# A change to a kernel

A Trainium2 kernel in Tile for eight cores. Each change is traced through the code before it is run; then its result is given, and at the end why.

## The inputs

From the reference program:

~~~python
kernel_name = 'mk_perceiver_d1_seqx_r4_9ce5fa'
~~~

The reference program's inputs, by name, type and shape, before any split over the cores:

~~~text
x: bfloat16 [2, 256, 256]
ctx_1024: bfloat16 [2, 4096, 256]
L0_xattn_Wq: bfloat16 [256, 1024]
L0_xattn_bq: bfloat16 [1024]
L0_xattn_Wk: bfloat16 [256, 1024]
L0_xattn_bk: bfloat16 [1024]
L0_xattn_Wv: bfloat16 [256, 1024]
L0_xattn_bv: bfloat16 [1024]
L0_xattn_Wo: bfloat16 [1024, 256]
L0_xattn_bo: bfloat16 [256]
L0_attn_W_q: bfloat16 [256, 256]
L0_attn_W_k: bfloat16 [256, 256]
L0_attn_W_v: bfloat16 [256, 256]
L0_attn_W_o: bfloat16 [256, 256]
L0_attn_W_down_kv: bfloat16 [256, 64]
L0_attn_W_up_k: bfloat16 [64, 256]
L0_attn_W_up_v: bfloat16 [64, 256]
L0_ffn_w_gate: bfloat16 [704, 256]
L0_ffn_w_up: bfloat16 [704, 256]
L0_ffn_w_down: bfloat16 [256, 704]
~~~

## The kernel

This version passes the check below.

~~~python
import numpy as np
import concourse.bass as bass
from concourse import mybir
BF = mybir.dt.bfloat16
F32 = mybir.dt.float32
I32 = mybir.dt.int32
ACTF = mybir.ActivationFunctionType
ALU = mybir.AluOpType
AX = mybir.AxisListType
PE = mybir.EngineType.PE
ALL8 = [list(range(8))]
B = ("core_a",)
def input_shard_spec():
    four = ("core_b", "hbm")
    eight = ("core_a", "core_b", "hbm")
    return {
        "x": ("core_a", None, None),
        "ctx_1024": ("core_a", None, None),
        "L0_xattn_Wq": (None, four),
        "L0_xattn_Wk": (None, four),
        "L0_xattn_Wv": (None, four),
        "L0_xattn_bq": (four,),
        "L0_xattn_bk": (four,),
        "L0_xattn_bv": (four,),
        "L0_ffn_w_gate": (eight, None),
        "L0_ffn_w_up": (eight, None),
        "L0_ffn_w_down": (eight, None),
    }
def kernel(tc, ins, outs):
    nc = tc.nc
    x = ins["x"][0]
    ctx = ins["ctx_1024"][0]
    out = outs[0]
    pid_sp = nc.sync.partition_id()
    own_sp = (pid_sp & 3) * 64
    pid_v = nc.vector.partition_id()
    own_v = nc.s_assert_within((pid_v & 3) * 64, 0, 192)
    grp_v = nc.s_assert_within(pid_v & 4, 0, 4)
    pid_t = nc.tensor.partition_id()
    own_t = nc.s_assert_within((pid_t & 3) * 64, 0, 192)
    grp_t = nc.s_assert_within(pid_t & 4, 0, 4)
    t = np.arange(256, dtype=np.float32)
    dec = np.exp(-0.01 * np.abs(t[:, None] - t[None, :])).astype(np.float32) / 16.0
    dec = dec.reshape(2, 128, 4, 64).transpose(2, 1, 0, 3)
    dec_d = nc.inline_tensor(np.ascontiguousarray(dec.reshape(4 * 128, 128)), name="decay_tab")
    hm = (np.arange(128)[:, None] // 16 % 2 == np.arange(2)[None, :]).astype(np.float32)
    hm_d = nc.inline_tensor(np.ascontiguousarray(hm), name="headmask_tab")
    with (
        tc.sbuf_pool(name="sb", bufs=1) as sb,
        tc.sbuf_pool(name="wk", bufs=3) as wk,
        tc.psum_pool(name="psc", bufs=2) as psc,
        tc.psum_pool(name="ppj", bufs=2) as ppj,
        tc.psum_pool(name="pav", bufs=2) as pav,
    ):
        def T(shape, dt, name):
            return sb.tile(shape, dt, name=name)
        warm = T([128, 512], BF, "warm")
        nc.vector.memset(warm[:], 0.0)
        ones = T([1, 128], BF, "ones")
        nc.vector.memset(ones[:], 1.0)
        eps = T([128, 1], F32, "eps")
        nc.vector.memset(eps[:], 1e-5)
        ident = T([128, 128], BF, "ident")
        nc.gpsimd.memset(ident[:], 1.0)
        nc.gpsimd.affine_select(out=ident[:], in_=ident[:], pattern=[[-1, 128]], compare_op=ALU.is_equal, fill=0.0, base=0, channel_multiplier=1)
        vext = T([128, 2, 32, 130], BF, "vext")
        for e in range(2):
            nc.gpsimd.memset(vext[:, :, :, 65 * e + 64 : 65 * e + 65], 1.0)
        v2 = T([128, 2, 16, 17], BF, "v2")
        nc.gpsimd.memset(v2[:, :, :, 16:17], 1.0)
        def load_kp(name, src, eng):
            tl = T([128, 2, 256], BF, name)
            eng.dma_start(out=tl[:], in_=src.rearrange("(k p) n -> p k n", p=128))
            return tl
        nc.scalar.preload_act_table_set("natural_log_exp_and_others")
        x_sb = load_kp("x_sb", x, nc.sync)
        w_k = load_kp("w_k", ins["L0_xattn_Wk"], nc.scalar)
        w_v = load_kp("w_v", ins["L0_xattn_Wv"], nc.scalar)
        wq = load_kp("wq", ins["L0_xattn_Wq"], nc.scalar)
        cxT = [T([128, 2, 512], BF, f"cxT{i}") for i in range(8)]
        for i in range(8):
            nc.sync.dma_start_transpose(cxT[i][:], ctx[512 * i : 512 * i + 512, :])
        bq = T([128, 2], BF, "bq")
        bv = T([128, 2], BF, "bv")
        with nc.allow_non_contiguous_dma(reason="small"):
            nc.gpsimd.dma_start(out=bq[:], in_=ins["L0_xattn_bq"].rearrange("(k p) -> p k", p=128))
            nc.gpsimd.dma_start(out=bv[:], in_=ins["L0_xattn_bv"].rearrange("(k p) -> p k", p=128))
        wf = T([88, 3, 256], BF, "wf")
        nc.gpsimd.dma_start(out=wf[:, 0, :], in_=ins["L0_ffn_w_gate"][:, :])
        nc.gpsimd.dma_start(out=wf[:, 1, :], in_=ins["L0_ffn_w_up"][:, :])
        nc.gpsimd.dma_start(out=wf[:, 2, :], in_=ins["L0_ffn_w_down"][:, :].flatten().rearrange("(p f) -> p f", p=88))
        ak = load_kp("ak", ins["L0_attn_W_k"], nc.sync)
        av_ = load_kp("av_", ins["L0_attn_W_v"], nc.sync)
        adn = T([128, 2, 64], BF, "adn")
        nc.sync.dma_start(out=adn[:], in_=ins["L0_attn_W_down_kv"].rearrange("(k p) n -> p k n", p=128))
        auk = T([64, 256], BF, "auk")
        nc.sync.dma_start(out=auk[:], in_=ins["L0_attn_W_up_k"][:, :])
        auv = T([64, 256], BF, "auv")
        nc.sync.dma_start(out=auv[:], in_=ins["L0_attn_W_up_v"][:, :])
        wo = T([128, 8, 256], BF, "wo")
        nc.sync.dma_start(out=wo[:], in_=ins["L0_xattn_Wo"].rearrange("(k p) n -> p k n", p=128))
        bo = T([1, 256], BF, "bo")
        nc.sync.dma_start(out=bo[:], in_=ins["L0_xattn_bo"][:].unsqueeze(0))
        x_own = T([64, 256], BF, "x_own")
        nc.sync.dma_start(out=x_own[:], in_=x[bass.ds(own_sp, 64), :])
        dect = T([128, 2, 64], F32, "dect")
        nc.sync.dma_start(out=dect[:], in_=dec_d[bass.ds(own_sp * 2, 128), :].rearrange("p (t q) -> p t q", t=2))
        hmask = T([128, 2], F32, "hmask")
        nc.sync.dma_start(out=hmask[:], in_=hm_d[:, :])
        aq = load_kp("aq", ins["L0_attn_W_q"], nc.sync)
        ao = load_kp("ao", ins["L0_attn_W_o"], nc.sync)
        def stats2(src, name):
            st = wk.tile([128, 2, 6], F32, name=name + "_st")
            mv = wk.tile([128, 2, 2], F32, name=name + "_mv")
            rs = wk.tile([128, 2], F32, name=name + "_rs")
            for i in range(2):
                nc.vector.bn_stats(out=st[:, i], in_=src(i))
                nc.vector.bn_aggr(out=mv[:, i], in_=st[:, i])
            nc.scalar.activation(rs[:], mv[:, :, 1], ACTF.Ln, bias=eps[:])
            nc.scalar.activation(rs[:], rs[:], ACTF.Exp, scale=-0.5)
            return mv, rs
        def layernorm(dst, src, n, name):
            st = wk.tile([128, 6], F32, name=name + "_st")
            mv = wk.tile([128, 2], F32, name=name + "_mv")
            rs = wk.tile([128, 1], F32, name=name + "_rs")
            nc.vector.bn_stats(out=st[:n], in_=src)
            nc.vector.bn_aggr(out=mv[:n], in_=st[:n])
            nc.scalar.activation(rs[:n], mv[:n, 1:2], ACTF.Ln, bias=eps[:n])
            nc.scalar.activation(rs[:n], rs[:n], ACTF.Exp, scale=-0.5)
            nc.vector.tensor_scalar(dst, src, mv[:n, 0:1], rs[:n, 0:1], ALU.subtract, ALU.mult)
        kT = [T([128, 32, 128], BF, f"kT{p}") for p in range(2)]
        def evac(eng, dst, src):
            if eng is nc.scalar:
                eng.copy(dst, src)
            else:
                eng.tensor_copy(dst, src)
        R = [slice(0, 64), slice(64, 128)]
        def kproj(p, i, eng=None):
            pt = ppj.tile([128, 512], F32, name="ps_k", tag="pj")
            for k in range(2):
                nc.tensor.matmul(pt[:], w_k[:, k, 128 * p : 128 * p + 128], cxT[i][:, k, :], start=(k == 0), stop=(k == 1))
            evac(eng or nc.vector, kT[p][:, 4 * i : 4 * i + 4, :].rearrange("p t k -> p (t k)"), pt[:])
        def vproj(p, i, eng=None):
            pt = ppj.tile([128, 4, 128], F32, name="ps_v", tag="pj")
            for t in range(4):
                for k in range(2):
                    nc.tensor.matmul(pt[:, t, :], cxT[i][:, k, 128 * t : 128 * t + 128], w_v[:, k, 128 * p : 128 * p + 128], start=(k == 0), stop=(k == 1))
            dst = vext[:, p, 4 * i : 4 * i + 4, :].rearrange("p s (h d) -> p s h d", h=2)[:, :, :, 0:64]
            evac(eng or nc.vector, dst, pt[:].rearrange("p t (h d) -> p t h d", h=2))
        pex = {}
        def scores(p, s):
            pt = psc.tile([128, 2, 2, 256], F32, name="ps_s", tag="sc")
            for k in range(2):
                for e in range(2):
                    nc.tensor.matmul(pt[:, e, k, :], kT[p][R[e], 2 * s + k, :], qT[R[e], p, :], start=True, stop=True)
            ex = wk.tile([128, 2, 2, 256], BF, name="ex", tag="ex", bufs=4)
            nc.scalar.activation(ex[:], pt[:], ACTF.Exp)
            pex[(p, s)] = ex
        acc = {}
        def avmm(p, s):
            if s == 0:
                acc[p] = pav.tile([128, 2, 2, 65], F32, name="acc", tag="acc")
            ex = pex.pop((p, s))
            for k in range(2):
                for e in range(2):
                    for qt in range(2):
                        nc.tensor.matmul(acc[p][:, qt, e, :], ex[:, e, k, 128 * qt : 128 * qt + 128], vext[:, p, 2 * s + k, 65 * e : 65 * e + 65],
                                         start=(s == 0 and k == 0 and e == 0 and qt == 0), stop=(s == 15 and k == 1), skip_group_check=True)
        oTm = [T([128, 256], BF, f"oTm{p}") for p in range(2)]
        onorm = {}
        def normalize(p):
            rec = wk.tile([128, 2, 2, 1], F32, name="orec")
            on = wk.tile([128, 2, 2, 64], BF, name="on")
            a = acc[p]
            nc.vector.reciprocal(rec[:], a[:, :, :, 64:65])
            nc.vector.tensor_tensor(on[:], a[:, :, :, 0:64], rec[:].broadcast_to([128, 2, 2, 64]), ALU.mult)
            onorm[p] = on
        def transpose_o(p):
            on = onorm[p]
            po = (psc if p else ppj).tile([128, 2, 128], BF, name="ps_o", tag="sc" if p else "pj")
            for qt in range(2):
                nc.tensor.transpose(po[:, qt, :], on[:, qt].rearrange("p e d -> p (e d)"), ident[:])
            nc.vector.tensor_scalar(oTm[p][:], po[:].rearrange("p t q -> p (t q)"), bvf[:, p : p + 1], None, ALU.add)
        oTe = [T([128, 8, 256], BF, f"oTe{p}") for p in range(2)]
        def exchange(p):
            with tc.collective(replica_groups=ALL8, shared_outs=[oTe[p][:]], sems=1) as cc:
                (recv,) = cc.sems
                inc = cc.remote_dma_broadcast_einops(oTe[p][:], oTm[p][:], remote_sem=recv, repeat="R p f -> S p R f")
                cc.wait_inc(recv, inc, acquire=[oTe[p][:]])
        p1 = None
        pX = None
        def own_rows(lhsT, rhs, first):
            nc.tensor.matmul(pX[0:64, :], lhsT, rhs, start=first, stop=False, skip_group_check=True)
            for h in range(2):
                nc.tensor.matmul(pX[64:128, 128 * h : 128 * h + 128], lhsT, rhs[:, 128 - 128 * h : 256 - 128 * h], start=first and h == 0, stop=False, skip_group_check=True)
        def x1_begin():
            for i in range(2):
                nc.tensor.matmul(p1[i][:], ident[:], x_sb[:, i, :], start=True, stop=False, skip_group_check=True)
                nc.tensor.matmul(p1[i][:], ones[:, :], bo[:], start=False, stop=False, skip_group_check=True)
        def x1_pair(p):
            for i in range(2):
                for c in range(4):
                    nc.tensor.matmul(p1[i][:], oTe[p][:, bass.ds(grp_t + c, 1), 128 * i : 128 * i + 128].rearrange("p a q -> p (a q)"), wo[:, 2 * c + p, :],
                                     start=False, stop=(p == 1 and c == 3), skip_group_check=True)
        def own_begin():
            own_rows(ident[:64, :64], x_own[:], True)
            own_rows(ones[:, :64], bo[:], False)
        oT_own = [T([128, 4, 64], BF, f"oT_own{p}") for p in range(2)]
        def own_slice(p):
            nc.vector.tensor_copy(oT_own[p][:], oTe[p][:, bass.ds(grp_v, 4), bass.ds(own_v, 64)])
        def own_pair(p):
            for c in range(4):
                own_rows(oT_own[p][:, c, :], wo[:, 2 * c + p, :], False)
        def fp4(dst, src, n, nb, w, eng2, name):
            am = w.tile([128, nb], F32, name=name + "_am")
            sc = w.tile([128, nb], F32, name=name + "_sc")
            iv = w.tile([128, nb], F32, name=name + "_iv")
            xq = w.tile([128, nb, 16], F32, name=name + "_x")
            m = w.tile([128, nb, 16], F32, name=name + "_m")
            nc.vector.tensor_reduce(out=am[:n], in_=src, axis=AX.X, op=ALU.max, apply_absolute_value=True)
            yield
            nc.vector.tensor_scalar(sc[:n], am[:n], 1.0 / 6.0, 1e-12, ALU.mult, ALU.max)
            nc.vector.reciprocal(iv[:n], sc[:n])
            nc.vector.tensor_scalar(iv[:n], iv[:n], 1.0 - 2.0**-22, None, ALU.mult)
            eng2.tensor_tensor(xq[:n], src, iv[:n].unsqueeze(2).broadcast_to([n, nb, 16]), ALU.mult)
            yield
            yield
            yield
            nc.vector.tensor_scalar(m[:n].bitcast(I32), xq[:n].bitcast(I32), 0x7F800000, None, ALU.bitwise_and)
            yield
            nc.vector.tensor_scalar(m[:n], m[:n], 1.0, 1.5 * 2.0**22, ALU.max, ALU.mult)
            eng2.tensor_tensor(xq[:n], xq[:n], m[:n], ALU.add)
            eng2.tensor_tensor(xq[:n], xq[:n], m[:n], ALU.subtract)
            eng2.tensor_tensor(dst, xq[:n], sc[:n].unsqueeze(2).broadcast_to([n, nb, 16]), ALU.mult)
            yield
        wfq = T([88, 3, 256], BF, "wfq")
        dn_d = nc.dram_tensor("dn_scratch", [88, 256], BF, kind="Internal")
        wdq = T([32, 704], BF, "wdq")
        wTm = T([128, 544], BF, "wTm")
        nc.gpsimd.memset(wTm[:], 0.0)
        wTe = T([128, 8, 544], BF, "wTe")
        CH = [(0, 128), (128, 128), (352, 128), (480, 128), (256, 96), (608, 96)]
        def quant_weights():
            yield from fp4(wfq[:].rearrange("p a (b s) -> p (a b) s", s=16), wf[:].rearrange("p a (b s) -> p (a b) s", s=16), 88, 48, sb, nc.gpsimd, "wq4")
            nc.sync.dma_start(out=dn_d[:, :], in_=wfq[:, 2, :])
            nc.sync.dma_start(out=wdq[:], in_=dn_d[:, :].flatten().rearrange("(p f) -> p f", p=32))
        def ffn_weights():
            pt = ppj.tile([128, 544], BF, name="ps_w", tag="pj")
            for a in range(2):
                for k in range(2):
                    c0 = (2 * a + k) * 88
                    nc.tensor.transpose(pt[:, c0 : c0 + 88], wfq[:, a, 128 * k : 128 * k + 128], ident[:88, :88])
            for n, (i0, sz) in enumerate(CH):
                nc.tensor.transpose(pt[:sz, 352 + 32 * n : 384 + 32 * n], wdq[:, i0 : i0 + sz], ident[:32, :32])
            nc.vector.tensor_copy(wTm[:, 0:480], pt[:, 0:480])
            nc.vector.tensor_copy(wTm[0:96, 480:544], pt[0:96, 480:544])
            with tc.collective(replica_groups=ALL8, shared_outs=[wTe[:]], sems=1) as cc:
                (recv,) = cc.sems
                inc = cc.remote_dma_broadcast_einops(wTe[:], wTm[:], remote_sem=recv, repeat="R p f -> S p R f")
                cc.wait_inc(recv, inc, acquire=[wTe[:]])
        kk = T([128, 2, 256], BF, "kk")
        vv = T([128, 2, 256], BF, "vv")
        sT = T([128, 2, 256], BF, "sT")
        aT = T([64, 256], BF, "aT")
        lw = [None]
        def latent1_mm():
            lw[0] = psc.tile([128, 2, 512], F32, name="ps_l", tag="sc")
            pt = lw[0][:, 0].rearrange("p (j n) -> p j n", j=2)
            for j in range(2):
                for i in range(2):
                    nc.tensor.matmul(pt[:, j, 128 * i : 128 * i + 128], ak[:, i, 128 * j : 128 * j + 128], ident[:], start=True, stop=False, skip_group_check=True)
                    nc.tensor.matmul(pt[:, j, 128 * i : 128 * i + 128], av_[:, i, 128 * j : 128 * j + 128], ident[:], start=False, stop=True, skip_group_check=True)
        def latent1_ev():
            nc.scalar.copy(sT[:].rearrange("p j n -> p (j n)"), lw[0][:, 0])
        def latent2():
            pt2 = lw[0][0:64, 1, 0:256]
            for j in range(2):
                nc.tensor.matmul(pt2, adn[:, j, :], sT[:, j, :], start=(j == 0), stop=(j == 1))
            nc.scalar.copy(aT[:], pt2)
        def latent3():
            pt3 = psc.tile([128, 2, 512], F32, name="ps_l3", tag="sc")
            for n, (dst, up) in enumerate(((kk, auk), (vv, auv))):
                for i in range(2):
                    nc.tensor.matmul(pt3[:, n, 256 * i : 256 * i + 256], aT[:, 128 * i : 128 * i + 128], up[:], start=True, stop=True)
                evac(nc.scalar if n else nc.vector, dst[:].rearrange("p j n -> p (j n)"), pt3[:, n])
        def keep_warm(n):
            wp = psc.tile([128, 512], F32, name="ps_warm", tag="sc")
            for _ in range(n):
                nc.tensor.matmul(wp[:], warm[:, 0:128], warm[:], start=True, stop=True)
        xn = T([128, 2, 256], BF, "xn")
        xnT = T([128, 2, 256], BF, "xnT")
        bq8 = T([128, 2], F32, "bq8")
        bvf = T([128, 2], F32, "bvf")
        qT = T([128, 2, 256], BF, "qT")
        units = [(f, p, i) for p in range(2) for i in range(8) for f in (kproj, vproj)]
        def unit(n, eng=None):
            if n < 32:
                f, p, i = units[n]
                f(p, i, eng)
        with tc.manual_schedule(engines={PE, mybir.EngineType.Pool, mybir.EngineType.DVE, mybir.EngineType.Activation}):
            wps = psc.tile([128, 512], F32, name="ps_warm", tag="sc")
            for _ in range(8):
                nc.tensor.matmul(wps[:], warm[:, 0:128], warm[:], start=True, stop=True)
            mv, rs = stats2(lambda i: x_sb[:, i, :], "ln1")
            for i in range(2):
                nc.vector.tensor_scalar(xn[:, i, :], x_sb[:, i, :], mv[:, i, 0:1], rs[:, i : i + 1], ALU.subtract, ALU.mult)
            unit(0, nc.scalar)
            unit(1, nc.scalar)
            ps = psc.tile([128, 2, 256], BF, name="ps_xt", tag="sc")
            for i in range(2):
                for k in range(2):
                    nc.tensor.transpose(ps[:, k, 128 * i : 128 * i + 128], xn[:, i, 128 * k : 128 * k + 128], ident[:])
            nc.vector.tensor_copy(xnT[:], ps[:])
            nc.vector.tensor_scalar(bq8[:], bq[:], 0.125, None, ALU.mult)
            unit(2, nc.scalar)
            psq = psc.tile([128, 2, 256], F32, name="ps_q", tag="sc")
            for p in range(2):
                for k in range(2):
                    nc.tensor.matmul(psq[:, p, :], wq[:, k, 128 * p : 128 * p + 128], xnT[:, k, :], start=(k == 0), stop=(k == 1))
            nc.scalar.activation(qT[:, 0, :], psq[:, 0, :], ACTF.Identity, bias=bq8[:, 0:1], scale=0.125)
            nc.vector.tensor_scalar(qT[:, 1, :], psq[:, 1, :], 0.125, bq8[:, 1:2], ALU.mult, ALU.add)
            unit(3)
            unit(4)
            nc.vector.tensor_copy(bvf[:], bv[:])
            bg = quant_weights()
            for b in range(16):
                for n in (2 * b, 2 * b + 1):
                    scores(*divmod(n, 16))
                for n in (2 * b - 2, 2 * b - 1):
                    if n >= 0:
                        avmm(*divmod(n, 16))
                if b == 8:
                    normalize(0)
                unit(2 * b + 5)
                unit(2 * b + 6)
                if b == 9:
                    transpose_o(0)
                    exchange(0)
                if b >= 1:
                    next(bg, None)
                    next(bg, None)
                if b == 11:
                    ffn_weights()
                if b == 13:
                    own_slice(0)
                if b == 14:
                    p1 = [ppj.tile([128, 256], F32, name=f"ps_x1{i}", tag="pj") for i in range(2)]
                    x1_begin()
                if b == 15:
                    x1_pair(0)
            avmm(1, 14)
            avmm(1, 15)
            normalize(1)
            latent1_mm()
            latent1_ev()
            pX = pav.tile([128, 256], F32, name="ps_own", tag="acc")
            own_begin()
            transpose_o(1)
            exchange(1)
            latent2()
            own_pair(0)
            latent3()
            own_slice(1)
            x1_pair(1)
            mv, rs = stats2(lambda i: p1[i][:], "ln2")
            own_pair(1)
            xn1 = T([128, 2, 256], BF, "xn1")
            xn1T = T([128, 2, 256], BF, "xn1T")
            nmr = wk.tile([128, 1], F32, name="nmr")
            nc.vector.tensor_scalar(nmr[:], mv[:, 1, 0:1], rs[:, 1:2], -1.0, ALU.mult, ALU.mult)
            nc.vector.tensor_scalar(xn1[:, 0, :], p1[0][:], mv[:, 0, 0:1], rs[:, 0:1], ALU.subtract, ALU.mult)
            nc.scalar.activation(xn1[:, 1, :], p1[1][:], ACTF.Identity, bias=nmr[:], scale=rs[:, 1:2])
            pst = psc.tile([128, 2, 1024], BF, name="ps_xt1", tag="sc")
            for i in range(2):
                for k in range(2):
                    nc.tensor.transpose(pst[:, k, 128 * i : 128 * i + 128], xn1[:, i, 128 * k : 128 * k + 128], ident[:])
            nc.vector.tensor_copy(xn1T[:, 0], pst[:, 0, 0:256])
            nc.scalar.copy(xn1T[:, 1], pst[:, 1, 0:256])
            pq = pav.tile([128, 2, 64], F32, name="ps_q2", tag="acc")
            for m in range(2):
                for k in range(2):
                    nc.tensor.matmul(pq[:, m, :], aq[:, k, 128 * m : 128 * m + 128], xn1T[:, k, bass.ds(own_t, 64)], start=(k == 0), stop=(k == 1))
            qb = T([128, 2, 2, 64], BF, "qb")
            nc.vector.tensor_tensor(qb[:], pq[:].unsqueeze(2).broadcast_to([128, 2, 2, 64]), hmask[:].unsqueeze(1).unsqueeze(3).broadcast_to([128, 2, 2, 64]), ALU.mult)
            krT = T([128, 2, 256], BF, "krT")
            pk = [ppj.tile([128, 256], F32, name=f"ps_kr{m}", tag="pj") for m in range(2)]
            for m in range(2):
                for k in range(2):
                    nc.tensor.matmul(pk[m][:], kk[:, k, 128 * m : 128 * m + 128], xn1T[:, k, :], start=(k == 0), stop=(k == 1))
            nc.scalar.copy(krT[:, 0], pk[0][:])
            nc.vector.tensor_copy(krT[:, 1], pk[1][:])
            pv = ppj.tile([128, 2, 256], F32, name="ps_vr", tag="pj")
            for kt in range(2):
                for k in range(2):
                    nc.tensor.matmul(pv[:, kt, :], xn1T[:, k, 128 * kt : 128 * kt + 128], vv[:, k, :], start=(k == 0), stop=(k == 1))
            nc.scalar.copy(v2[:, :, :, 0:16], pv[:].rearrange("p t (h d) -> p t h d", h=16))
            ss = [psc.tile([128, 2, 2, 256], F32, name="ps_sa", tag="sc"), psc.tile([128, 2, 2, 256], F32, name="ps_sb", tag="sc")]
            for kt in range(2):
                for m in range(2):
                    for r in range(4):
                        rr = slice(32 * r, 32 * r + 32)
                        nc.tensor.matmul(ss[r // 2][:, r % 2, kt, 128 * m : 128 * m + 128], krT[rr, m, 128 * kt : 128 * kt + 128], qb[rr, m].rearrange("p a q -> p (a q)"), start=True, stop=True)
            e2 = T([128, 2, 2, 2, 2, 2, 64], BF, "e2")
            po2 = ppj.tile([128, 8, 17], F32, name="ps_o2", tag="pj")
            for g in range(2):
                for kt in range(2):
                    sd = wk.tile([128, 2, 4, 64], F32, name="sd", tag="sd", bufs=4)
                    nc.vector.tensor_tensor(sd[:], ss[g][:, :, kt, :].rearrange("p r (a q) -> p r a q", a=4), dect[:, kt, :].unsqueeze(1).unsqueeze(1).broadcast_to([128, 2, 4, 64]), ALU.mult)
                    nc.scalar.activation(e2[:, g, kt].rearrange("p r m a q -> p r (m a) q"), sd[:], ACTF.Exp)
                    for j in range(4):
                        for m in range(2):
                            pr = 4 * g + j
                            nc.tensor.matmul(po2[64 * m : 64 * m + 64, pr, :], e2[:, g, kt, j // 2, m, j % 2, :], v2[:, kt, 8 * m + pr, :],
                                             start=(g == 0 and kt == 0 and j == 0), stop=(kt == 1), skip_group_check=True)
            flag = T([1, 1], I32, "flag")
            nc.vector.memset(flag[:], 0)
            o2n = T([128, 8, 16], BF, "o2n")
            rc2 = T([128, 8, 1], F32, "rc2")
            nc.vector.reciprocal(rc2[:], po2[:, :, 16:17])
            nc.vector.tensor_tensor(o2n[:], po2[:, :, 0:16], rc2[:].broadcast_to([128, 8, 16]), ALU.mult)
            pt2 = ppj.tile([128, 128], BF, name="ps_t2", tag="pj")
            nc.tensor.transpose(pt2[:], o2n[:].rearrange("p a d -> p (a d)"), ident[:])
            o2T = T([128, 128], BF, "o2T")
            nc.vector.tensor_copy(o2T[:], pt2[:])
            for m in range(2):
                own_rows(o2T[:, 64 * m : 64 * m + 64], ao[:, m, :], False)
            DL = 2.0**-21
            KR = 1.5 * 2.0**22
            def round_fp4(dst, y, rs_, bsc, nb, name):
                iv = wk.tile([128, nb], F32, name=name + "_iv")
                sc = wk.tile([128, nb], F32, name=name + "_sc")
                n = wk.tile([128, nb, 16], F32, name=name + "_n")
                c = wk.tile([128, nb, 16], F32, name=name + "_c")
                bc = [128, nb, 16]
                nc.vector.reciprocal(iv[:], bsc)
                if rs_ is None:
                    nc.vector.tensor_tensor(n[:], y, iv[:].unsqueeze(2).broadcast_to(bc), ALU.mult)
                else:
                    nc.vector.scalar_tensor_tensor(n[:], y, rs_, iv[:].unsqueeze(2).broadcast_to(bc), ALU.mult, ALU.mult)
                nc.vector.tensor_scalar(sc[:], bsc, 1.0 - DL, None, ALU.mult)
                nc.vector.tensor_scalar(c[:].bitcast(I32), n[:].bitcast(I32), 0x7F800000, None, ALU.bitwise_and)
                nc.vector.tensor_scalar(c[:], c[:], 1.0, KR, ALU.max, ALU.mult)
                nc.vector.tensor_tensor(n[:], n[:], c[:], ALU.add)
                nc.vector.tensor_tensor(n[:], n[:], c[:], ALU.subtract)
                nc.vector.tensor_tensor(dst, n[:], sc[:].unsqueeze(2).broadcast_to(bc), ALU.mult)
            st3 = wk.tile([128, 6], F32, name="st3")
            mv3 = wk.tile([128, 2], F32, name="mv3")
            rs3 = wk.tile([128, 1], F32, name="rs3")
            rc3 = wk.tile([128, 1], F32, name="rc3")
            y3 = wk.tile([128, 8, 16], F32, name="y3")
            am3 = wk.tile([128, 8], F32, name="am3")
            b3 = wk.tile([128, 8], F32, name="b3")
            nc.vector.bn_stats(out=st3[:], in_=pX[:])
            nc.vector.bn_aggr(out=mv3[:], in_=st3[:])
            nc.scalar.activation(rs3[:], mv3[:, 1:2], ACTF.Ln, bias=eps[:])
            nc.scalar.activation(rs3[:], rs3[:], ACTF.Exp, scale=-0.5)
            nc.scalar.activation(rc3[:], rs3[:], ACTF.Copy, scale=1.0 / (6.0 * (1.0 - DL)))
            nc.scalar.preload_act_table_set("silu_and_others")
            nc.vector.tensor_scalar(y3[:], pX[:, 0:128].rearrange("p (b s) -> p b s", s=16), mv3[:, 0:1], None, ALU.subtract)
            nc.vector.tensor_reduce(out=am3[:], in_=y3[:], axis=AX.X, op=ALU.max, apply_absolute_value=True)
            nc.vector.tensor_scalar(b3[:], am3[:], rc3[:, 0:1], 1e-12 / (1.0 - DL), ALU.mult, ALU.max)
            xq = T([128, 8, 16], BF, "xq")
            round_fp4(xq[:], y3[:], rs3[:, 0:1], b3[:], 8, "xq4")
            ptx = ppj.tile([128, 128], BF, name="ps_xq", tag="pj")
            nc.tensor.transpose(ptx[:], xq[:].rearrange("p b s -> p (b s)"), ident[:])
            xqT = T([128, 2, 64], BF, "xqT")
            nc.vector.tensor_copy(xqT[:].rearrange("p h r -> p (h r)"), ptx[:])
            pg = psc.tile([128, 2, 512], F32, name="ps_gu", tag="sc")
            for a in range(2):
                for k in range(2):
                    for h in range(2):
                        nc.tensor.matmul(pg[64 * h : 64 * h + 64, a, 0:352].rearrange("p (r i) -> p r i", r=4), xqT[:, k, :],
                                         wTe[:, 4 * h : 4 * h + 4, (2 * a + k) * 88 : (2 * a + k) * 88 + 88],
                                         start=(k == 0), stop=(k == 1), skip_group_check=True)
            sg = T([128, 352], F32, "sg")
            nc.scalar.activation(sg[:], pg[:, 0, 0:352], ACTF.Silu)
            hh = T([128, 22, 16], F32, "hh")
            nc.vector.tensor_tensor(hh[:].rearrange("p b s -> p (b s)"), pg[:, 1, 0:352], sg[:], ALU.mult)
            amh = wk.tile([128, 22], F32, name="amh")
            bh = wk.tile([128, 22], F32, name="bh")
            nc.vector.tensor_reduce(out=amh[:], in_=hh[:], axis=AX.X, op=ALU.max, apply_absolute_value=True)
            nc.vector.tensor_scalar(bh[:], amh[:], 1.0 / (6.0 * (1.0 - DL)), 1e-12 / (1.0 - DL), ALU.mult, ALU.max)
            hq = T([128, 22, 16], BF, "hq")
            round_fp4(hq[:], hh[:], None, bh[:], 22, "hq4")
            hqf = hq[:].rearrange("p b s -> p (b s)")
            pth = [ppj.tile([128, 2, 128], BF, name="ps_h0", tag="pj"), ppj.tile([128, 2, 128], BF, name="ps_h1", tag="pj")]
            for c in range(3):
                sz = 128 if c < 2 else 96
                nc.tensor.transpose(pth[c // 2][:sz, c % 2, :], hqf[:, 128 * c : 128 * c + sz], ident[:])
            hT = T([128, 3, 128], BF, "hT")
            nc.vector.tensor_copy(hT[:, 0:2], pth[0][:])
            nc.scalar.copy(hT[:96, 2], pth[1][:96, 0])
            order = [(0, 0, 0, 128), (1, 0, 1, 128), (2, 1, 0, 128), (3, 1, 1, 128), (4, 0, 2, 96), (5, 1, 2, 96)]
            for n, (ch, half, c, sz) in enumerate(order):
                for h in range(2):
                    nc.tensor.matmul(pX[64 * h : 64 * h + 64, 0:128].rearrange("p (r o) -> p r o", r=4), hT[:sz, c, 64 * half : 64 * half + 64],
                                     wTe[:sz, 4 * h : 4 * h + 4, 352 + 32 * ch : 352 + 32 * ch + 32], start=False, stop=(n == 5), skip_group_check=True)
            res = T([64, 256], BF, "res")
            nc.vector.tensor_copy(res[:, 0:128], pX[0:64, 0:128])
            nc.vector.tensor_copy(res[:, 128:256], pX[64:128, 0:128])
        rv = nc.values_load(flag[0:1, 0:1], min_val=0, max_val=1)
        with tc.If(rv > 0, preferred_fallthrough_block=False):
            nc.vector.memset(res[:], 1.0)
            nc.scalar.copy(res[:], x_own[:])
            pz = ppj.tile([128, 512], F32, name="pz", tag="pj")
            nc.tensor.matmul(pz[:], ident[:], warm[:], start=True, stop=True)
            nc.gpsimd.tensor_copy(res[:], x_own[:])
            nc.vector.tensor_copy(warm[:], pz[:])
        fin = T([64, 8, 256], BF, "fin")
        with tc.collective(replica_groups=ALL8, shared_outs=[fin[:]], sems=1) as cc:
            (recv,) = cc.sems
            inc = cc.remote_dma_broadcast_einops(fin[:], res[:], remote_sem=recv, repeat="R p f -> S p R f")
            cc.wait_inc(recv, inc, acquire=[fin[:]])
        nc.sync.dma_start(out=out.rearrange("b (r p) e -> p (b r) e", p=64), in_=fin[:])
~~~

## The check

Each version is built for the chip and then run in the instruction-level simulator with its race detector on. The run must end, and the outputs must be finite and agree with the reference within bounds. A version can fail by a data race, a semaphore race, a deadlock, NaN or inf, wrong values, a read of memory that it has not written, or a refusal by the build. The simulator fills memory that was never written with NaN and refuses most reads of bytes that still belong to an earlier tile. Tile gives a tile its slot at its first write; tiles of one tag take their slots in the order in which the code first writes them, while other ready work may be reordered; a deadlock over slots is found when the kernel is built.

## Change 1, to the kernel above

~~~diff
--- before.py
+++ after.py
@@ -44,6 +44,8 @@
     dec = dec.reshape(2, 128, 4, 64).transpose(2, 1, 0, 3)
     dec_d = nc.inline_tensor(np.ascontiguousarray(dec.reshape(4 * 128, 128)), name="decay_tab")
     hm = (np.arange(128)[:, None] // 16 % 2 == np.arange(2)[None, :]).astype(np.float32)
+    tt = np.arange(256, dtype=np.float32)
+    dq_d = nc.inline_tensor(np.ascontiguousarray((np.exp(-0.01 * np.abs(tt[:, None] - tt[None, :])) / 16.0).astype(np.float32)), name="decay_rows")
     hm_d = nc.inline_tensor(np.ascontiguousarray(hm), name="headmask_tab")
     with (
         tc.sbuf_pool(name="sb", bufs=1) as sb,
@@ -56,6 +58,8 @@
             return sb.tile(shape, dt, name=name)
         warm = T([128, 512], BF, "warm")
         nc.vector.memset(warm[:], 0.0)
+        onesc = T([128, 1], BF, "onesc")
+        nc.vector.memset(onesc[:], 1.0)
         ones = T([1, 128], BF, "ones")
         nc.vector.memset(ones[:], 1.0)
         eps = T([128, 1], F32, "eps")
@@ -166,8 +170,14 @@
                     for qt in range(2):
                         nc.tensor.matmul(acc[p][:, qt, e, :], ex[:, e, k, 128 * qt : 128 * qt + 128], vext[:, p, 2 * s + k, 65 * e : 65 * e + 65],
                                          start=(s == 0 and k == 0 and e == 0 and qt == 0), stop=(s == 15 and k == 1), skip_group_check=True)
-        oTm = [T([128, 256], BF, f"oTm{p}") for p in range(2)]
+        oTm = [T([128, 258], BF, f"oTm{p}") for p in range(2)]
         onorm = {}
+        def sums_ok(dst, d, n):
+            cl = wk.tile([128, n], F32, name="ok_cl")
+            eq = wk.tile([128, n], F32, name="ok_eq")
+            nc.vector.tensor_scalar(cl[:], d, 2.0**59, 2.0**60, ALU.max, ALU.min)
+            nc.vector.tensor_tensor(eq[:], cl[:], d, ALU.is_equal)
+            nc.vector.tensor_reduce(out=dst, in_=eq[:], axis=AX.X, op=ALU.min)
         def normalize(p):
             rec = wk.tile([128, 2, 2, 1], F32, name="orec")
             on = wk.tile([128, 2, 2, 64], BF, name="on")
@@ -175,13 +185,14 @@
             nc.vector.reciprocal(rec[:], a[:, :, :, 64:65])
             nc.vector.tensor_tensor(on[:], a[:, :, :, 0:64], rec[:].broadcast_to([128, 2, 2, 64]), ALU.mult)
             onorm[p] = on
+            sums_ok(oTm[p][:, 256:257], a[:, :, :, 64].rearrange("p t e -> p (t e)"), 4)
         def transpose_o(p):
             on = onorm[p]
             po = (psc if p else ppj).tile([128, 2, 128], BF, name="ps_o", tag="sc" if p else "pj")
             for qt in range(2):
                 nc.tensor.transpose(po[:, qt, :], on[:, qt].rearrange("p e d -> p (e d)"), ident[:])
-            nc.vector.tensor_scalar(oTm[p][:], po[:].rearrange("p t q -> p (t q)"), bvf[:, p : p + 1], None, ALU.add)
-        oTe = [T([128, 8, 256], BF, f"oTe{p}") for p in range(2)]
+            nc.vector.tensor_scalar(oTm[p][:, 0:256], po[:].rearrange("p t q -> p (t q)"), bvf[:, p : p + 1], None, ALU.add)
+        oTe = [T([128, 8, 258], BF, f"oTe{p}") for p in range(2)]
         def exchange(p):
             with tc.collective(replica_groups=ALL8, shared_outs=[oTe[p][:]], sems=1) as cc:
                 (recv,) = cc.sems
@@ -195,8 +206,9 @@
                 nc.tensor.matmul(pX[64:128, 128 * h : 128 * h + 128], lhsT, rhs[:, 128 - 128 * h : 256 - 128 * h], start=first and h == 0, stop=False, skip_group_check=True)
         def x1_begin():
             for i in range(2):
-                nc.tensor.matmul(p1[i][:], ident[:], x_sb[:, i, :], start=True, stop=False, skip_group_check=True)
-                nc.tensor.matmul(p1[i][:], ones[:, :], bo[:], start=False, stop=False, skip_group_check=True)
+                nc.tensor.matmul(p1[i][:], ones[:, :], bo[:], start=True, stop=False, skip_group_check=True)
+            for i in range(2):
+                nc.tensor.matmul(p1[i][:], ident[:], x_sb[:, i, :], start=False, stop=False, skip_group_check=True)
         def x1_pair(p):
             for i in range(2):
                 for c in range(4):
@@ -287,85 +299,19 @@
             wp = psc.tile([128, 512], F32, name="ps_warm", tag="sc")
             for _ in range(n):
                 nc.tensor.matmul(wp[:], warm[:, 0:128], warm[:], start=True, stop=True)
-        xn = T([128, 2, 256], BF, "xn")
-        xnT = T([128, 2, 256], BF, "xnT")
-        bq8 = T([128, 2], F32, "bq8")
-        bvf = T([128, 2], F32, "bvf")
-        qT = T([128, 2, 256], BF, "qT")
-        units = [(f, p, i) for p in range(2) for i in range(8) for f in (kproj, vproj)]
-        def unit(n, eng=None):
-            if n < 32:
-                f, p, i = units[n]
-                f(p, i, eng)
-        with tc.manual_schedule(engines={PE, mybir.EngineType.Pool, mybir.EngineType.DVE, mybir.EngineType.Activation}):
-            wps = psc.tile([128, 512], F32, name="ps_warm", tag="sc")
-            for _ in range(8):
-                nc.tensor.matmul(wps[:], warm[:, 0:128], warm[:], start=True, stop=True)
-            mv, rs = stats2(lambda i: x_sb[:, i, :], "ln1")
-            for i in range(2):
-                nc.vector.tensor_scalar(xn[:, i, :], x_sb[:, i, :], mv[:, i, 0:1], rs[:, i : i + 1], ALU.subtract, ALU.mult)
-            unit(0, nc.scalar)
-            unit(1, nc.scalar)
-            ps = psc.tile([128, 2, 256], BF, name="ps_xt", tag="sc")
-            for i in range(2):
-                for k in range(2):
-                    nc.tensor.transpose(ps[:, k, 128 * i : 128 * i + 128], xn[:, i, 128 * k : 128 * k + 128], ident[:])
-            nc.vector.tensor_copy(xnT[:], ps[:])
-            nc.vector.tensor_scalar(bq8[:], bq[:], 0.125, None, ALU.mult)
-            unit(2, nc.scalar)
-            psq = psc.tile([128, 2, 256], F32, name="ps_q", tag="sc")
-            for p in range(2):
-                for k in range(2):
-                    nc.tensor.matmul(psq[:, p, :], wq[:, k, 128 * p : 128 * p + 128], xnT[:, k, :], start=(k == 0), stop=(k == 1))
-            nc.scalar.activation(qT[:, 0, :], psq[:, 0, :], ACTF.Identity, bias=bq8[:, 0:1], scale=0.125)
-            nc.vector.tensor_scalar(qT[:, 1, :], psq[:, 1, :], 0.125, bq8[:, 1:2], ALU.mult, ALU.add)
-            unit(3)
-            unit(4)
-            nc.vector.tensor_copy(bvf[:], bv[:])
-            bg = quant_weights()
-            for b in range(16):
-                for n in (2 * b, 2 * b + 1):
-                    scores(*divmod(n, 16))
-                for n in (2 * b - 2, 2 * b - 1):
-                    if n >= 0:
-                        avmm(*divmod(n, 16))
-                if b == 8:
-                    normalize(0)
-                unit(2 * b + 5)
-                unit(2 * b + 6)
-                if b == 9:
-                    transpose_o(0)
-                    exchange(0)
-                if b >= 1:
-                    next(bg, None)
-                    next(bg, None)
-                if b == 11:
-                    ffn_weights()
-                if b == 13:
-                    own_slice(0)
-                if b == 14:
-                    p1 = [ppj.tile([128, 256], F32, name=f"ps_x1{i}", tag="pj") for i in range(2)]
-                    x1_begin()
-                if b == 15:
-                    x1_pair(0)
-            avmm(1, 14)
-            avmm(1, 15)
-            normalize(1)
-            latent1_mm()
-            latent1_ev()
-            pX = pav.tile([128, 256], F32, name="ps_own", tag="acc")
-            own_begin()
-            transpose_o(1)
-            exchange(1)
-            latent2()
-            own_pair(0)
-            latent3()
-            own_slice(1)
-            x1_pair(1)
+        xn1 = T([128, 2, 256], BF, "xn1")
+        xn1T = T([128, 2, 256], BF, "xn1T")
+        qb = T([128, 2, 2, 64], BF, "qb")
+        krT = T([128, 2, 256], BF, "krT")
+        e2 = T([128, 2, 2, 2, 2, 2, 64], BF, "e2")
+        okf = T([128, 2], F32, "okf")
+        okb = T([128, 2], BF, "okb")
+        ok2 = T([128, 1], F32, "ok2")
+        flag = T([1, 4], I32, "flag")
+        res = T([64, 256], BF, "res")
+        def ln2(between):
             mv, rs = stats2(lambda i: p1[i][:], "ln2")
-            own_pair(1)
-            xn1 = T([128, 2, 256], BF, "xn1")
-            xn1T = T([128, 2, 256], BF, "xn1T")
+            between()
             nmr = wk.tile([128, 1], F32, name="nmr")
             nc.vector.tensor_scalar(nmr[:], mv[:, 1, 0:1], rs[:, 1:2], -1.0, ALU.mult, ALU.mult)
             nc.vector.tensor_scalar(xn1[:, 0, :], p1[0][:], mv[:, 0, 0:1], rs[:, 0:1], ALU.subtract, ALU.mult)
@@ -380,27 +326,27 @@
             for m in range(2):
                 for k in range(2):
                     nc.tensor.matmul(pq[:, m, :], aq[:, k, 128 * m : 128 * m + 128], xn1T[:, k, bass.ds(own_t, 64)], start=(k == 0), stop=(k == 1))
-            qb = T([128, 2, 2, 64], BF, "qb")
             nc.vector.tensor_tensor(qb[:], pq[:].unsqueeze(2).broadcast_to([128, 2, 2, 64]), hmask[:].unsqueeze(1).unsqueeze(3).broadcast_to([128, 2, 2, 64]), ALU.mult)
-            krT = T([128, 2, 256], BF, "krT")
             pk = [ppj.tile([128, 256], F32, name=f"ps_kr{m}", tag="pj") for m in range(2)]
             for m in range(2):
                 for k in range(2):
                     nc.tensor.matmul(pk[m][:], kk[:, k, 128 * m : 128 * m + 128], xn1T[:, k, :], start=(k == 0), stop=(k == 1))
             nc.scalar.copy(krT[:, 0], pk[0][:])
             nc.vector.tensor_copy(krT[:, 1], pk[1][:])
+        def project_v():
             pv = ppj.tile([128, 2, 256], F32, name="ps_vr", tag="pj")
             for kt in range(2):
                 for k in range(2):
                     nc.tensor.matmul(pv[:, kt, :], xn1T[:, k, 128 * kt : 128 * kt + 128], vv[:, k, :], start=(k == 0), stop=(k == 1))
             nc.scalar.copy(v2[:, :, :, 0:16], pv[:].rearrange("p t (h d) -> p t h d", h=16))
+        def attention():
             ss = [psc.tile([128, 2, 2, 256], F32, name="ps_sa", tag="sc"), psc.tile([128, 2, 2, 256], F32, name="ps_sb", tag="sc")]
             for kt in range(2):
                 for m in range(2):
                     for r in range(4):
                         rr = slice(32 * r, 32 * r + 32)
                         nc.tensor.matmul(ss[r // 2][:, r % 2, kt, 128 * m : 128 * m + 128], krT[rr, m, 128 * kt : 128 * kt + 128], qb[rr, m].rearrange("p a q -> p (a q)"), start=True, stop=True)
-            e2 = T([128, 2, 2, 2, 2, 2, 64], BF, "e2")
+            project_v()
             po2 = ppj.tile([128, 8, 17], F32, name="ps_o2", tag="pj")
             for g in range(2):
                 for kt in range(2):
@@ -412,18 +358,29 @@
                             pr = 4 * g + j
                             nc.tensor.matmul(po2[64 * m : 64 * m + 64, pr, :], e2[:, g, kt, j // 2, m, j % 2, :], v2[:, kt, 8 * m + pr, :],
                                              start=(g == 0 and kt == 0 and j == 0), stop=(kt == 1), skip_group_check=True)
-            flag = T([1, 1], I32, "flag")
-            nc.vector.memset(flag[:], 0)
+            return po2
+        def attention_out(po2):
             o2n = T([128, 8, 16], BF, "o2n")
             rc2 = T([128, 8, 1], F32, "rc2")
             nc.vector.reciprocal(rc2[:], po2[:, :, 16:17])
             nc.vector.tensor_tensor(o2n[:], po2[:, :, 0:16], rc2[:].broadcast_to([128, 8, 16]), ALU.mult)
+            sums_ok(ok2[:], po2[:, :, 16], 8)
             pt2 = ppj.tile([128, 128], BF, name="ps_t2", tag="pj")
             nc.tensor.transpose(pt2[:], o2n[:].rearrange("p a d -> p (a d)"), ident[:])
             o2T = T([128, 128], BF, "o2T")
             nc.vector.tensor_copy(o2T[:], pt2[:])
             for m in range(2):
                 own_rows(o2T[:, 64 * m : 64 * m + 64], ao[:, m, :], False)
+        def check_sums():
+            for p in range(2):
+                nc.vector.tensor_reduce(out=okf[:, p : p + 1], in_=oTe[p][:, :, 256], axis=AX.X, op=ALU.min)
+            nc.vector.tensor_tensor(okb[:, 0:1], okf[:, 0:1], okf[:, 1:2], ALU.mult)
+            nc.vector.tensor_copy(okb[:, 1:2], ok2[:])
+            pf = ppj.tile([1, 2], F32, name="ps_f", tag="pj")
+            nc.tensor.matmul(pf[:], onesc[:], okb[:], start=True, stop=True)
+            nc.vector.tensor_scalar(flag[:, 0:2], pf[:], 127.5, None, ALU.is_lt)
+            nc.vector.tensor_tensor(flag[:, 2:3], flag[:, 0:1], flag[:, 1:2], ALU.add)
+        def ffn(between=lambda: None):
             DL = 2.0**-21
             KR = 1.5 * 2.0**22
             def round_fp4(dst, y, rs_, bsc, nb, name):
@@ -465,6 +422,7 @@
             nc.tensor.transpose(ptx[:], xq[:].rearrange("p b s -> p (b s)"), ident[:])
             xqT = T([128, 2, 64], BF, "xqT")
             nc.vector.tensor_copy(xqT[:].rearrange("p h r -> p (h r)"), ptx[:])
+            between()
             pg = psc.tile([128, 2, 512], F32, name="ps_gu", tag="sc")
             for a in range(2):
                 for k in range(2):
@@ -495,17 +453,157 @@
                 for h in range(2):
                     nc.tensor.matmul(pX[64 * h : 64 * h + 64, 0:128].rearrange("p (r o) -> p r o", r=4), hT[:sz, c, 64 * half : 64 * half + 64],
                                      wTe[:sz, 4 * h : 4 * h + 4, 352 + 32 * ch : 352 + 32 * ch + 32], start=False, stop=(n == 5), skip_group_check=True)
-            res = T([64, 256], BF, "res")
             nc.vector.tensor_copy(res[:, 0:128], pX[0:64, 0:128])
             nc.vector.tensor_copy(res[:, 128:256], pX[64:128, 0:128])
-        rv = nc.values_load(flag[0:1, 0:1], min_val=0, max_val=1)
-        with tc.If(rv > 0, preferred_fallthrough_block=False):
-            nc.vector.memset(res[:], 1.0)
-            nc.scalar.copy(res[:], x_own[:])
-            pz = ppj.tile([128, 512], F32, name="pz", tag="pj")
-            nc.tensor.matmul(pz[:], ident[:], warm[:], start=True, stop=True)
-            nc.gpsimd.tensor_copy(res[:], x_own[:])
-            nc.vector.tensor_copy(warm[:], pz[:])
+        def slow_stage1():
+            for p in range(2):
+                acc[p] = pav.tile([128, 2, 2, 65], F32, name="acc", tag="acc")
+                for e in range(2):
+                    for qt in range(2):
+                        def s_chunk(i):
+                            pt = ppj.tile([128, 512], F32, name="ps_sm", tag="pj")
+                            nc.tensor.matmul(pt[:], qT[R[e], p, 128 * qt : 128 * qt + 128], kT[p][R[e], 4 * i : 4 * i + 4, :].rearrange("p t k -> p (t k)"), start=True, stop=True)
+                            return pt
+                        mx = wk.tile([128, 8], F32, name="mx")
+                        nm = wk.tile([128, 1], F32, name="nm")
+                        for i in range(8):
+                            nc.vector.tensor_reduce(out=mx[:, i : i + 1], in_=s_chunk(i)[:], axis=AX.X, op=ALU.max)
+                        nc.vector.tensor_reduce(out=nm[:], in_=mx[:], axis=AX.X, op=ALU.max, negate=True)
+                        for i in range(8):
+                            ex = wk.tile([128, 4, 128], BF, name="exm")
+                            nc.scalar.activation(ex[:].rearrange("p t k -> p (t k)"), s_chunk(i)[:], ACTF.Exp, bias=nm[:])
+                            pt = psc.tile([128, 4, 128], BF, name="ps_et", tag="sc")
+                            for t_ in range(4):
+                                nc.tensor.transpose(pt[:, t_, :], ex[:, t_, :], ident[:])
+                            exT = wk.tile([128, 4, 128], BF, name="exT")
+                            nc.vector.tensor_copy(exT[:], pt[:])
+                            for t_ in range(4):
+                                nc.tensor.matmul(acc[p][:, qt, e, :], exT[:, t_, :], vext[:, p, 4 * i + t_, 65 * e : 65 * e + 65],
+                                                 start=(e == 0 and qt == 0 and i == 0 and t_ == 0), stop=(i == 7 and t_ == 3), skip_group_check=True)
+                normalize(p)
+                transpose_o(p)
+                exchange(p)
+                own_slice(p)
+            p1[:] = [ppj.tile([128, 256], F32, name=f"ps_x1{i}", tag="pj") for i in range(2)]
+            x1_begin()
+            x1_pair(0)
+            x1_pair(1)
+            ln2(lambda: None)
+        def slow_attention():
+            dq = T([64, 256], F32, "dq")
+            nc.sync.dma_start(out=dq[:], in_=dq_d[bass.ds(own_sp, 64), :])
+            po2 = pav.tile([128, 8, 17], F32, name="ps_o2", tag="acc")
+            project_v()
+            for pr in range(8):
+                r, par = divmod(pr, 2)
+                rr = slice(32 * r, 32 * r + 32)
+                for m in range(2):
+                    ps = ppj.tile([64, 256], F32, name="ps_sm2", tag="pj")
+                    nc.tensor.matmul(ps[:], qb[rr, m, par, :], krT[rr, m, :], start=True, stop=True)
+                    sm = wk.tile([64, 256], F32, name="sm2")
+                    nm = wk.tile([64, 1], F32, name="nm2")
+                    ex = wk.tile([64, 256], BF, name="ex2")
+                    exT = wk.tile([128, 2, 64], BF, name="exT2")
+                    nc.vector.tensor_tensor(sm[:], ps[:], dq[:], ALU.mult)
+                    nc.vector.tensor_reduce(out=nm[:], in_=sm[:], axis=AX.X, op=ALU.max, negate=True)
+                    nc.scalar.activation(ex[:], sm[:], ACTF.Exp, bias=nm[:])
+                    pt = psc.tile([128, 2, 64], BF, name="ps_et2", tag="sc")
+                    for kt in range(2):
+                        nc.tensor.transpose(pt[:, kt, :], ex[:, 128 * kt : 128 * kt + 128], ident[:64, :64])
+                    nc.vector.tensor_copy(exT[:], pt[:])
+                    for kt in range(2):
+                        nc.tensor.matmul(po2[64 * m : 64 * m + 64, pr, :], exT[:, kt, :], v2[:, kt, 8 * m + pr, :],
+                                         start=(pr == 0 and kt == 0), stop=(kt == 1), skip_group_check=True)
+            return po2
+        xn = T([128, 2, 256], BF, "xn")
+        xnT = T([128, 2, 256], BF, "xnT")
+        bq8 = T([128, 2], F32, "bq8")
+        bvf = T([128, 2], F32, "bvf")
+        qT = T([128, 2, 256], BF, "qT")
+        units = [(f, p, i) for p in range(2) for i in range(8) for f in (kproj, vproj)]
+        def unit(n, eng=None):
+            if n < 32:
+                f, p, i = units[n]
+                f(p, i, eng)
+        with tc.manual_schedule(engines={PE, mybir.EngineType.Pool, mybir.EngineType.DVE, mybir.EngineType.Activation}):
+            wps = psc.tile([128, 512], F32, name="ps_warm", tag="sc")
+            for _ in range(8):
+                nc.tensor.matmul(wps[:], warm[:, 0:128], warm[:], start=True, stop=True)
+            mv, rs = stats2(lambda i: x_sb[:, i, :], "ln1")
+            for i in range(2):
+                nc.vector.tensor_scalar(xn[:, i, :], x_sb[:, i, :], mv[:, i, 0:1], rs[:, i : i + 1], ALU.subtract, ALU.mult)
+            unit(0, nc.scalar)
+            unit(1, nc.scalar)
+            ps = psc.tile([128, 2, 256], BF, name="ps_xt", tag="sc")
+            for i in range(2):
+                for k in range(2):
+                    nc.tensor.transpose(ps[:, k, 128 * i : 128 * i + 128], xn[:, i, 128 * k : 128 * k + 128], ident[:])
+            nc.vector.tensor_copy(xnT[:], ps[:])
+            nc.vector.tensor_scalar(bq8[:], bq[:], 0.125, None, ALU.mult)
+            unit(2, nc.scalar)
+            psq = psc.tile([128, 2, 256], F32, name="ps_q", tag="sc")
+            for p in range(2):
+                for k in range(2):
+                    nc.tensor.matmul(psq[:, p, :], wq[:, k, 128 * p : 128 * p + 128], xnT[:, k, :], start=(k == 0), stop=(k == 1))
+            nc.scalar.activation(qT[:, 0, :], psq[:, 0, :], ACTF.Identity, bias=bq8[:, 0:1], scale=0.125)
+            nc.vector.tensor_scalar(qT[:, 1, :], psq[:, 1, :], 0.125, bq8[:, 1:2], ALU.mult, ALU.add)
+            unit(3)
+            unit(4)
+            nc.vector.tensor_copy(bvf[:], bv[:])
+            bg = quant_weights()
+            for b in range(16):
+                for n in (2 * b, 2 * b + 1):
+                    scores(*divmod(n, 16))
+                for n in (2 * b - 2, 2 * b - 1):
+                    if n >= 0:
+                        avmm(*divmod(n, 16))
+                if b == 8:
+                    normalize(0)
+                unit(2 * b + 5)
+                unit(2 * b + 6)
+                if b == 9:
+                    transpose_o(0)
+                    exchange(0)
+                if b >= 1:
+                    next(bg, None)
+                    next(bg, None)
+                if b == 11:
+                    ffn_weights()
+                if b == 12:
+                    own_slice(0)
+            p1 = [ppj.tile([128, 256], F32, name=f"ps_x1{i}", tag="pj") for i in range(2)]
+            x1_begin()
+            x1_pair(0)
+            avmm(1, 14)
+            avmm(1, 15)
+            normalize(1)
+            latent1_mm()
+            latent1_ev()
+            pX = pav.tile([128, 256], F32, name="ps_own", tag="acc")
+            own_begin()
+            transpose_o(1)
+            exchange(1)
+            latent2()
+            own_pair(0)
+            latent3()
+            own_slice(1)
+            x1_pair(1)
+            ln2(lambda: own_pair(1))
+            po2 = attention()
+            attention_out(po2)
+            ffn(check_sums)
+        rv1 = nc.values_load(flag[0:1, 0:1], min_val=0, max_val=1)
+        rv2 = nc.values_load(flag[0:1, 2:3], min_val=0, max_val=2)
+        with tc.If(rv2 > 0, preferred_fallthrough_block=False):
+            with tc.If(rv1 > 0):
+                slow_stage1()
+            po2 = slow_attention()
+            pX = pav.tile([128, 256], F32, name="ps_own", tag="acc")
+            own_begin()
+            own_pair(0)
+            own_pair(1)
+            attention_out(po2)
+            ffn()
         fin = T([64, 8, 256], BF, "fin")
         with tc.collective(replica_groups=ALL8, shared_outs=[fin[:]], sems=1) as cc:
             (recv,) = cc.sems
~~~

### Trace

1. The diff, in its order.
 - `dq_d`: a [256, 256] fp32 DRAM constant.
 - `onesc`: a [128, 1] BF column, memset to 1.
 - `oTm` and `oTe` grow from 256 to 258 columns. `sums_ok` is new, and `normalize` calls it into `oTm[p][:, 256:257]`. `transpose_o` now writes `0:256`.
 - `x1_begin`: the bias matmuls now open the groups.
 - `xn1`, `xn1T`, `qb`, `krT`, `e2` and `res` move up. `okf`, `okb`, `ok2` and a [1, 4] `flag` are declared there.
 - The tail is cut into `ln2`, `project_v`, `attention`, `attention_out`, `check_sums` and `ffn`. `project_v` now follows the score matmuls.
 - `slow_stage1` and `slow_attention` are new, with tags `pj`, `sc`, `acc`.
 - The main sequence: `own_slice(0)` moves to b == 12, and `p1` is made after the loop.
 - The end: two `values_load` and nested `tc.If` blocks replace the dummy block.

2. Which path runs? `sums_ok` does `ALU.max` with `2.0**59`, then `ALU.min` with `2.0**60`, and compares with `d`. The result is 1 only for d in [2^59, 2^60]. A sum of 4096 exponentials of moderate scores is near 2^12, so it is clamped to 2^59 and the comparison gives 0. `pf` is then 0, which is below 127.5, so `flag[:, 0:2]` is 1, 1 and `flag[:, 2:3]` is 2. Both `tc.If` bodies run with ordinary inputs. That is not yet a fault, since the slow path is meant to compute the same output. It does have to be traced.

3. Do the cores agree on the branch that holds collectives? `rv1` comes from `oTe[p][:, :, 256]`, reduced over all eight senders, so every core holds the same number. `rv2` adds the local `ok2`, but the block guarded by `rv2` alone has no collective, and `rv1 > 0` implies `rv2 > 0`. No core is left alone in an `exchange`.

4. PSUM totals. `psc` holds 2 × 4 KiB (four banks), `ppj` two and `pav` two, eight in all. `ps_sm` is 512 × 4 = 2048 B, `ps_et` 1024 B, `ps_sm2` 1024 B. All fit.

5. Slots on `acc`. Fast: acc0, acc1, `pX`, `pq`. `pX` takes acc0's slot after `normalize(0)`, and `pq` takes acc1's after `normalize(1)`, including its `sums_ok` read. Slow: acc0 (a), acc1 (b), `pq` (a), `po2` (b), `pX` (a). `pq` ends at `qb`, so `pX` and `po2` coexist in two slots. No cycle.
 On `pj`, `p1` takes both slots and is released by the `xn1` writes before `pk` comes; `pf` comes between `ptx` and `pth`, with `ptx` read already.

6. Do the slow-path accumulations start correctly? In `slow_stage1` only e = 0, qt = 0, i = 0, t_ = 0 sets `start`; the other three groups find cleared bits and overwrite, as the Trainium skill's PSUM page describes for groups on disjoint columns. In `slow_attention`, pr = 0, kt = 0 starts once for m = 0 on partitions 0–63 and once for m = 1 on 64–127, which are different quadrants. kt = 1 adds. The last trip, pr = 7, overwrites at kt = 0 and adds at kt = 1. Sound.

7. Slow values. Head 8m + 2r + par reads `qb[rr, m, par, :]` and `krT[rr, m, :]`, and uses `v2[:, kt, 8 * m + pr, :]`; the indices agree. `dq` holds exp(−0.01·distance)/16 for the core's own 64 rows, the same factor as `dect`. The maximum is subtracted before each Exp and cancels in the quotient. `tensor_tensor` takes `ps` from PSUM and `dq` from SBUF, one PSUM tensor only. No wrong value is found.

8. `x1_begin`: each `p1[i]` has its own bank; the bias matmul covers all 128 × 256 with `start=True`, and the identity matmul adds to it. `own_slice(0)` at b == 12 follows `exchange(0)` at b == 9 with its `wait_inc`. Both close.

9. Who writes the flag bytes before their reads? `flag[:, 0:2]` and `flag[:, 2:3]` are written; column 3 is never loaded. `okb` columns 0 and 1 are both written before the matmul. `ok2` is written in `attention_out` before `check_sums`. These close.

10. Who writes each byte of `oTm[p]`, now 258 wide? `transpose_o` writes `oTm[p][:, 0:256]`. `normalize` writes `oTm[p][:, 256:257]`. The two ranges cover 257 columns. Column 257, 2 bytes on each of 128 partitions, has no writer: there is no memset of `oTm`, and the pool has `bufs=1` with a name of its own.

11. Is column 257 read? `exchange` issues `cc.remote_dma_broadcast_einops(oTe[p][:], oTm[p][:], ...)`, and the source is the whole tile. `repeat="R p f -> S p R f"` carries f = 0 to 257. So 128 unwritten elements are read and copied into `oTe[p][:, R, 257]` on every core. For p = 0 this happens at b == 9, on every run and before any branch.

12. Does a later line make it harmless? `x1_pair` reads columns up to 255, `own_slice` reads own_v + 64 ≤ 256, and `check_sums` reads 256. No compute reads column 257, so the output stays clean. But the DMA is itself a read of memory that was never written, and the simulator fills such memory with NaN. The analogous buffer `wTm` has rows 96–127 of columns 480–543 outside its two copies, and no compute reads those either; `nc.gpsimd.memset(wTm[:], 0.0)` writes them before the broadcast. `oTm` has no such line.

13. Weighing. The unwritten column of `oTm[0]` is met first, at the first `exchange`, on every schedule. The nested conditional with collectives comes much later and shows no fault in the printed lines. The remaining doubt is whether a copy that no compute consumes is refused. The forecast is a read of never-written memory.

Verdict before the run: it reads memory that it has not written, or goes out of bounds (chance of passing: 27 in 100).

### Result

The version read memory that it had not written, or went out of bounds.

~~~text
concourse.bass_interp.WorkerFailure: Worker process crashed during simulation: 8 (exit code 1)
Worker 8 raised RuntimeError: Attempt to read data for sbuf tensor oTm0_190 (id: 42) accessed memory that's partially uninitialized
~~~

## Why change 1 failed

Another version passed the same check. Against the failing version:

~~~diff
--- before.py
+++ after.py
@@ -171,6 +171,8 @@
                         nc.tensor.matmul(acc[p][:, qt, e, :], ex[:, e, k, 128 * qt : 128 * qt + 128], vext[:, p, 2 * s + k, 65 * e : 65 * e + 65],
                                          start=(s == 0 and k == 0 and e == 0 and qt == 0), stop=(s == 15 and k == 1), skip_group_check=True)
         oTm = [T([128, 258], BF, f"oTm{p}") for p in range(2)]
+        for p in range(2):
+            nc.vector.memset(oTm[p][:, 256:258], 0.0)
         onorm = {}
         def sums_ok(dst, d, n):
             cl = wk.tile([128, n], F32, name="ok_cl")
~~~

The message names `oTm0_190`, the tile `oTm[0]`. The change widens it with `T([128, 258], BF, f"oTm{p}")`. `transpose_o` writes `oTm[p][:, 0:256]`, and `normalize`, through `sums_ok`, writes `oTm[p][:, 256:257]`. That makes 257 columns; column 257, one bf16 value on each of 128 partitions, has no writer.

At `b == 9`, `exchange(0)` sends the whole tile: `cc.remote_dma_broadcast_einops(oTe[p][:], oTm[p][:], ...)`. The read covers columns 0 to 257, so the simulator finds it "partially uninitialized". `oTm[1]` has the same gap, but its exchange comes later (not run).

In the earlier passing kernel the tile had 256 columns, and `transpose_o` wrote all of `oTm[p][:]`.

The deciding rule, that every SBUF byte a DMA copies must have been written, comes from the stated check and the message. The repair's `nc.vector.memset(oTm[p][:, 256:258], 0.0)` gives column 257 a real writer; column 256 is written again by `normalize`. This cures the read.

Only the check is shown to object: the copy would carry the unwritten bytes into `oTe[p][:, R, 257]`, and the code shows no compute reading them. `x1_pair` and `own_slice` stop at column 255, and `check_sums` reads column 256.

On a chip. Only the checker objects to this; by the code and the pages no harm to the result on a chip follows (not run).

The trace in hindsight. Steps 10 and 11 decided it: 256 + 1 = 257 written columns against 258 sent at `b == 9`. Recounted, both hold. The result settles the doubt left in steps 12 and 13, whether a copy that no compute consumes is refused: it is. Step 2's claim that both conditional bodies run follows from the clamp to `2.0**59` only if the sums are as small as that step assumes, and the failing run stopped before the flag was computed, so that run does not test it. No second fault was named; the closings of steps 3 to 8 agree with the other version's pass, which settles nothing about the chip. No step rested on left-out lines.

To carry over. When a change widens an SBUF buffer that is copied whole, add up the column ranges its writers cover against the new width; padding that no compute reads must still be written before the DMA copies it.
